# A change to a kernel

A Trainium2 kernel in Tile. Each change is traced through the code before it is run; then its result is given, and at the end why.

## The inputs

The reference program's inputs, by name, type and shape:

~~~text
L0_attn_x: float32 [8, 512, 128]
L0_attn_W_q: float32 [128, 128]
L0_attn_b_q: float32 [128]
L0_attn_W_k: float32 [128, 128]
L0_attn_b_k: float32 [128]
L0_attn_W_v: float32 [128, 128]
L0_attn_b_v: float32 [128]
L0_attn_W_o: float32 [128, 128]
L0_attn_b_o: float32 [128]
L0_attn_rel_k_table: float32 [5, 8]
L0_attn_rel_v_table: float32 [5, 8]
L0_ffn_Wqkv: float32 [6, 128, 3072]
L0_ffn_q_scale: float32 [6, 64]
L0_ffn_k_scale: float32 [6, 64]
L0_ffn_Wo: float32 [6, 1024, 128]
L0_ffn_ln_g: float32 [6, 128]
L0_ffn_ln_b: float32 [6, 128]
L0_ffn_W1: float32 [6, 128, 682]
L0_ffn_b1: float32 [6, 682]
L0_ffn_W2: float32 [6, 341, 128]
L0_ffn_b2: float32 [6, 128]
~~~

## The kernel

This version passes the check below.

~~~python
import math
from contextlib import ExitStack
import numpy as np
import concourse.bass as bass
import concourse.tile as tile
from concourse import mybir
from concourse._compat import with_exitstack
from concourse.masks import make_identity
F32 = mybir.dt.float32
F32R = mybir.dt.float32r
BF16 = mybir.dt.bfloat16
I32 = mybir.dt.int32
AF = mybir.ActivationFunctionType
ALU = mybir.AluOpType
AX = mybir.AxisListType
PSUM = bass.MemoryType.PSUM
P = 128
B, S, E = 8, 512, 128
NT = S // P
NEG = -1.0e30
AH, AD = 16, 8
VW = AH * (AD + 1) + 32 - (AD + 1)
INV = 1.0 / math.sqrt(AD)
PSA = (2, 3, 2)
GROUPS = (((0, 1, 2, 3),), ((0, 1), (2, 3)), ((0,), (1,), (2,), (3,)), ((0,), (1,), (2,), (3,)))
RING = 5
LAG = 4
READY = 13
ENG = dict(ou="A", qs="P", ks="P", mask="P", p6=9)
EARLY = ((6 * 44, 8, 9), (8 * 44 + 9, 2, 9))
DEPTH = 6
H, D = 16, 64
INNER = H * D
W = 32
ORDERS = (
    "p0 p1 v0 f s0 w2 + p2 f p3 q0 f f q1 s1 w2 k0 v1 w1 a0 r a1 w1 k1 v2 v3",
    "p0 s0 w2 p1 p2 v0 q0 f p3 f + f q1 s1 w2 k0 v1 w1 a0 r a1 w1 k1 v2 v3 f",
    "p0 p1 s0 w2 v0 v1 f p2 q0 q1 p3 s1 w2 k0 w1 + a0 r a1 w1 k1 v2 v3",
    "p0 p1 s0 w2 v0 f p2 q0 + q1 p3 v1 s1 w2 k0 w1 a0 r a1 w1 k1 v2 v3",
)
AHEAD = {17 - t: ("table", (t,)) for t in range(NT)}
AHEAD |= {28 - 3 * c: ("projection", (c,)) for c in range(4)}
PSB = (2, 6)
VAR = {'Z': '', 'N': '', 'C': '0', 'D': 0, 'hl': 'P', 'xl': 'P', 'fl': 'P', 'v': 'AAAA', 'q': 'AA', 'k': 'AA', 'pr': 'P', 'R5': 0, 'lo2': 'V'}
NW = P // W
QK_SCALE = 8.0
DFF = int(E * 4 * 2 / 3)
FCH = [(c, min(P, DFF - c)) for c in range(0, DFF, P)]
LN_EPS = 1e-5
LATE = ((slice(0, E // 2), 0), (slice(E // 2, E), 1))
RSQRT = float(0x5F3759DF)
def rsqrt(nc, y, x, t, s=None):
    v = nc.vector
    v.tensor_scalar(y.bitcast(I32), x.bitcast(I32), -0.5, RSQRT, ALU.mult, ALU.add)
    v.tensor_mul(t, x, y)
    v.tensor_mul(t, t, y)
    if s is None:
        v.scalar_tensor_tensor(t, t, -10 / 3, t, ALU.add, ALU.mult)
    else:
        v.tensor_scalar_add(s, t, -10 / 3)
        v.tensor_mul(t, t, s)
    v.scalar_tensor_tensor(y, t, 5.0, y, ALU.add, ALU.mult)
    v.tensor_mul(t, x, y)
    v.scalar_tensor_tensor(t, t, -0.5 * (3 / 8) ** 3, y, ALU.mult, ALU.mult)
    v.scalar_tensor_tensor(y, t, 1.5 * (3 / 8), y, ALU.add, ALU.mult)
@with_exitstack
def kernel_body(ctx: ExitStack, tc: tile.TileContext, i: dict, out: bass.AP):
    nc = tc.nc
    const = ctx.enter_context(tc.tile_pool(name="const", bufs=1))
    state = ctx.enter_context(tc.tile_pool(name="state", bufs=1))
    ident = const.tile([P, P], F32, name="ident")
    make_identity(nc, ident)
    ident_b = const.tile([P, P], BF16, name="ident_b")
    nc.vector.tensor_copy(ident_b, ident)
    xt = state.tile([P, B, S + 1], F32, name="xt")
    nc.vector.memset(xt[:, :, 0:1], 0.0)
    spare = {}
    layers = local_layers(tc, i, ident, ident_b, xt, out, spare)
    rel_attention(tc, i, ident, ident_b, xt, out, layers, spare)
    for _ in layers:
        pass
@with_exitstack
def rel_attention(ctx: ExitStack, tc, i, ident, ident_b, xt, out, layers, spare):
    nc = tc.nc
    next(layers)
    cp = ctx.enter_context(tc.tile_pool(name="a_const", bufs=1))
    p2 = ctx.enter_context(tc.tile_pool(name="a_p2", bufs=2))
    p6 = ctx.enter_context(tc.tile_pool(name="a_p6", bufs=ENG["p6"]))
    p9 = ctx.enter_context(tc.tile_pool(name="a_p9", bufs=9))
    ps_e = ctx.enter_context(tc.tile_pool(name="a_e", bufs=PSA[1], space=PSUM))
    ps_t = ctx.enter_context(tc.tile_pool(name="a_t", bufs=PSA[2], space=PSUM))
    ps_o = ctx.enter_context(tc.tile_pool(name="a_o", bufs=1, space=PSUM))
    spare["pool"] = ps_t
    before = ExitStack()
    bp = before.enter_context(tc.tile_pool(name="a_before", bufs=2, side="right"))
    ps_s = before.enter_context(tc.tile_pool(name="a_s", bufs=PSA[0], space=PSUM, side="right"))
    work = {}
    def rows(x, b):
        return x[b].rearrange("(t p) e -> p t e", p=P)
    def fetch(b):
        x = bp.tile([P, NT, E], F32, name="a_x", bufs=1)
        nc.sync.dma_start(out=x, in_=rows(i["x"], b))
        work[b] = {"x": x, "own": [], "v": [], "kv": [], "q": [], "p": {}}
    def fetch_again(b):
        x = work[b]["x"] = p2.tile([P, NT, E], F32, name="a_res", bufs=1)
        nc.sync.dma_start(out=x, in_=rows(i["x"], b))
        nc.gpsimd.tensor_add(x, x, bias["o"].unsqueeze(1).to_broadcast([P, NT, E]))
    fetch(0)
    weights = cp.tile([P, 4 * E], F32, name="a_weights")
    nc.scalar.dma_start(out=weights, in_=i["a_weights"])
    wqkv, wo = weights[:, : 3 * E], weights[:, 3 * E :]
    given = p2.tile([P, 4 * E + 6 * AD], F32, name="a_biases", tag="a_held", bufs=1)
    nc.sync.dma_start(out=given, in_=i["a_biases"].partition_broadcast(P))
    bias = {n: given[:, k * E : (k + 1) * E] for k, n in enumerate("qkvo")}
    for k, n in enumerate(("k0", "k1", "k2", "v0", "v1", "v2")):
        bias[n] = bp.tile([P, E], F32, name=f"a_bias_{n}", bufs=1)
        nc.gpsimd.tensor_add(
            bias[n].rearrange("p (h d) -> p h d", d=AD),
            bias[n[0]].rearrange("p (h d) -> p h d", d=AD),
            given[:, 4 * E + k * AD : 4 * E + (k + 1) * AD]
            .unsqueeze(1)
            .to_broadcast([P, AH, AD]),
        )
    masks = p2.tile([P, 2 * (P + 1) + 1], F32, name="a_masks", tag="a_res", bufs=1)
    nc.scalar.dma_start(out=masks, in_=i["a_masks"])
    mask_b = bp.tile([P, P + 1], BF16, name="a_mask_b", bufs=1)
    nc.gpsimd.tensor_copy(mask_b, masks[:, : P + 1])
    mask = bp.tile([P, S], F32, name="a_mask", bufs=1)
    nc.gpsimd.memset(mask, 0.0)
    nc.gpsimd.tensor_copy(mask[:, S - P - 1 :], masks[:, : P + 1])
    first = cp.tile([P, 1], F32, name="a_first")
    nc.gpsimd.tensor_copy(first, masks[:, 2 * (P + 1) :])
    kept = [n % RING for n in range(B * NT - 2, B * NT)]
    qz = [
        (cp if n in kept else bp).tile([P, 4, 4, P], F32R, name=f"a_qz{n}", bufs=1)
        for n in range(RING)
    ]
    kTs = [
        (cp if n == (B - 1) % 2 else bp).tile([P, 4, S], F32R, name=f"a_kT{n}", bufs=1)
        for n in range(2)
    ]
    qs, ks = [], []
    for n in range(2):
        t = bp.tile([P, AH, 32], F32, name=f"a_qs{n}", bufs=1)
        nc.gpsimd.memset(t[:, :, 3 * AD :], 0.0)
        qs.append(t)
    for n in range(2):
        t = bp.tile([P, AH, 32], F32, name=f"a_ks{n}", bufs=1)
        nc.gpsimd.memset(t[:, :, 3 * AD :], 0.0)
        nc.gpsimd.memset(t[:, :, 3 * AD : 3 * AD + 2], 1.0)
        ks.append(t)
    vs = [cp.tile([P, NT, VW], F32, name=f"a_v{n}") for n in range(2)]
    for n in "qo":
        kept = cp.tile([P, E], F32, name=f"a_bias_{n}")
        nc.gpsimd.tensor_copy(kept, bias[n])
        bias[n] = kept
    xT = bp.tile([P, S + 1], F32, name="a_xT", bufs=1)
    nc.gpsimd.memset(xT[:, 0:1], 0.0)
    zero = bp.tile([P, 1], F32, name="a_zero", bufs=1)
    nc.gpsimd.memset(zero, 0.0)
    def clear(n):
        for g in range(4):
            rows_of_g = qz[n][:, g].rearrange("p j q -> p (j q)")
            if n:
                nc.scalar.copy(rows_of_g, zero.to_broadcast([P, S]))
            else:
                nc.vector.memset(rows_of_g.bitcast(F32), 0.0)
    def clear_values():
        for v in vs:
            nc.gpsimd.memset(v, 0.0)
            nc.gpsimd.memset(v[:, :, AD : AH * (AD + 1) : AD + 1], 1.0)
    def of_head(v, t):
        return v[:, t, : AH * (AD + 1)].rearrange("p (h d) -> p h d", d=AD + 1)[:, :, 0:AD]
    def heads(t):
        return t.rearrange("p (h d) -> p h d", d=AD)
    def wide(t):
        return t.unsqueeze(2).to_broadcast([P, AH, AD])
    def twice(t):
        return heads(t).unsqueeze(2).to_broadcast([P, AH, 2, AD])
    def turn(src):
        tr = ps_t.tile([P, 4, P], F32, name="a_turn_ps", tag="t")
        for g in range(4):
            nc.tensor.transpose(
                tr[:, g, :], src[:, 4 * g : 4 * g + 4, :].rearrange("p h r -> p (h r)"), ident
            )
        return tr
    latest = {}
    def norm(b):
        x = work[b]["x"]
        bn = bp.tile([P, NT, 6], F32, name="a_bn")
        mv = bp.tile([P, NT, 2], F32, name="a_mv")
        for t in range(NT):
            stats = nc.vector.bn_stats(bn[:, t, :], x[:, t, :])
            if t == 0 and latest:
                tc.add_manual_dep(
                    stats.ins,
                    latest["maxima"].ins.name,
                    mybir.DependencyInfo(mybir.DependencyClass.NoSync, mybir.DependencyReason.DATA),
                    reason="maxima first",
                )
            nc.vector.bn_aggr(mv[:, t, :], bn[:, t, :])
        var = bp.tile([P, NT], F32, name="a_var")
        nc.vector.tensor_scalar_add(var, mv[:, :, 1], LN_EPS)
        rstd = bp.tile([P, NT], F32, name="a_rstd")
        rsqrt(nc, rstd, var, bp.tile([P, NT], F32, name="a_rt"))
        for t in range(NT):
            nc.vector.tensor_scalar(
                x[:, t, :], x[:, t, :], mv[:, t, 0:1], rstd[:, t : t + 1], ALU.subtract, ALU.mult
            )
    def turn_x(b):
        tr = ps_t.tile([P, NT, P], F32, name="a_xn_ps", tag="t")
        for t in range(NT):
            nc.tensor.transpose(tr[:, t, :], work[b]["x"][:, t, :], ident)
        nc.scalar.copy(xT[:, 1 : S + 1], tr.rearrange("p t q -> p (t q)"))
        for r, c in LATE:
            nc.scalar.copy(xt[r, b, c : c + S], tr[r])
    def project(b, t):
        w = work[b]
        ps = ps_t.tile([P, 3, E], F32, name="a_tok_ps", tag="t")
        nc.tensor.matmul(
            ps.rearrange("p a e -> p (a e)"),
            lhsT=xT[:, 1 + t * P : 1 + (t + 1) * P],
            rhs=wqkv,
            start=True,
            stop=True,
        )
        ps1 = ps_t.tile([P, 2, E], F32, name="a_tok1_ps", tag="t")
        nc.tensor.matmul(
            ps1.rearrange("p a e -> p (a e)"),
            lhsT=xT[:, t * P : (t + 1) * P],
            rhs=wqkv[:, E:],
            start=True,
            stop=True,
        )
        q = bp.tile([P, E], F32, name="a_q")
        nc.vector.tensor_add(q, ps[:, 0, :], bias["q"])
        k0 = bp.tile([P, E], F32, name="a_k0", bufs=1)
        nc.vector.tensor_add(k0, ps[:, 1, :], bias["k0"])
        kv = bp.tile([P, 2, E], F32, name="a_kv", bufs=4)
        nc.scalar.copy(kv, ps[:, 1:3, :])
        kv1 = bp.tile([P, 2, E], F32, name="a_kv1", bufs=4)
        nc.scalar.copy(kv1, ps1)
        w["kv"].append((kv, kv1))
        qr, kr = qs[t % 2], ks[t % 2]
        hi = qr[:, :, 0 : 2 * AD].rearrange("p h (a d) -> p h a d", a=2)
        nc.scalar.copy(hi.bitcast(F32R), twice(q))
        (nc.gpsimd if ENG["qs"]=="P" else nc.vector).tensor_sub(qr[:, :, 2 * AD : 3 * AD].bitcast(F32R), heads(q), qr[:, :, 0:AD])
        hi = kr[:, :, 0 : 4 * AD].rearrange("p h (a d) -> p h a d", a=4)[:, :, 0:3:2, :]
        nc.scalar.copy(hi.bitcast(F32R), twice(k0))
        (nc.gpsimd if ENG["ks"]=="P" else nc.vector).tensor_sub(kr[:, :, AD : 2 * AD].bitcast(F32R), heads(k0), kr[:, :, 0:AD])
        w["q"].append(q)
    def own(b, t):
        w = work[b]
        q, (kv, kv1) = w["q"][t], w["kv"][t]
        k1 = bp.tile([P, E], F32, name="a_k1", tag="a_k1", bufs=1)
        k2 = bp.tile([P, E], F32, name="a_k2", bufs=1)
        nc.gpsimd.tensor_add(k1, kv1[:, 0, :], bias["k1"])
        nc.gpsimd.tensor_add(k2, kv[:, 0, :], bias["k2"])
        s = p9.tile([P, 3, AH], F32, name="a_s", bufs=12)
        nc.gpsimd.tensor_mul(k1, k1, q)
        nc.gpsimd.tensor_mul(k2, k2, q)
        nc.vector.tensor_reduce(s[:, 1, :], heads(k1), AX.X, ALU.add)
        nc.vector.tensor_reduce(s[:, 2, :], heads(k2), AX.X, ALU.add)
        if t == 0:
            nc.vector.tensor_scalar_add(s[:, 1, :], s[:, 1, :], first)
        w["own"].append(s)
    def rows_of(b, t):
        return qz[(NT * b + t) % RING]
    def turn_q(b, t):
        q = bp.tile([P, 4, P], F32, name="a_qT", bufs=1)
        nc.scalar.copy(q.bitcast(F32R), turn(qs[t % 2]))
        for j in range(4):
            r = slice(32 * j, 32 * j + 32)
            nc.sync.dma_start(
                out=rows_of(b, t)[r, :, j, :].bitcast(F32), in_=q[r]
            )
    def turn_k(b, t):
        w = work[b]
        if t == 0:
            w["kT"] = kTs[b % 2]
        nc.scalar.copy(w["kT"][:, :, t * P : (t + 1) * P], turn(ks[t % 2]))
    def maxima(b, t, g):
        w = work[b]
        s = w["own"][t]
        n = (t + 1) * P
        m = {1: 4, 2: 2, 3: 1, 4: 1}[t + 1]
        first_key = max(t * P - 1, 0)
        width = n - first_key
        for j in range(0, 4, m):
            sc = ps_s.tile([P, S], F32, name="a_sc_ps")
            sc = sc[:, : m * n].rearrange("p (a k) -> p a k", a=m)
            if m > 1:
                nc.tensor.matmul(
                    sc[:, :, first_key:],
                    lhsT=ident_b,
                    rhs=mask_b[:, P + 1 - width :].unsqueeze(1).to_broadcast([P, m, width]),
                    start=True,
                    stop=False,
                    skip_group_check=True,
                )
            for a in range(m):
                nc.tensor.matmul(
                    sc[:, a, :],
                    lhsT=rows_of(b, t)[:, g, j + a, :],
                    rhs=w["kT"][:, g, :n],
                    start=m == 1,
                    stop=a == m - 1,
                    skip_group_check=True,
                )
            h = 4 * g + j
            if m > 1:
                latest["maxima"] = nc.vector.reduce_max(s[:, 0, h : h + m], sc, axis=AX.X)
            else:
                latest["maxima"] = nc.vector.tensor_tensor_reduce(
                    out=sc[:, 0, :],
                    in0=sc[:, 0, :],
                    in1=mask[:, S - n :],
                    scale=1.0,
                    scalar=-3.0e38,
                    op0=ALU.add,
                    op1=ALU.max,
                    accum_out=s[:, 0, h : h + 1],
                )
            yield
    def take_off(b, t):
        w = work[b]
        s = w["own"][t]
        nm = bp.tile([P, AH], F32, name="a_nm")
        nc.vector.tensor_reduce(
            nm, s.rearrange("p a h -> p h a"), AX.X, ALU.max, negate=True
        )
        parts = w["parts"] = bp.tile([P, 4, 2, 4], F32, name="a_parts")
        hi, lo = (parts[:, :, n, :].rearrange("p j g -> p g j") for n in range(2))
        of = nm.rearrange("p (g j) -> p g j", j=4)
        nc.vector.tensor_copy(hi.bitcast(F32R), of)
        nc.vector.tensor_sub(lo.bitcast(F32R), of, hi)
        s = s[:, 1:3, :]
        nc.gpsimd.tensor_add(s, s, nm.unsqueeze(1).to_broadcast([P, 2, AH]))
        nc.scalar.activation(s, s, AF.Exp, scale=INV)
    def turn_maxima(b, t):
        tr = ps_t.tile([32, P], F32, name="a_nm_ps", tag="t")
        nc.tensor.transpose(tr, work[b]["parts"].rearrange("p j r g -> p (j r g)"), ident)
        nmT = bp.tile([32, P], F32, name="a_nmT")
        nc.scalar.copy(nmT.bitcast(F32R), tr)
        for j in range(4):
            r = 32 * j + 3 * AD
            nc.sync.dma_start(
                out=rows_of(b, t)[r : r + 2, :, j, :].bitcast(F32),
                in_=nmT[8 * j : 8 * j + 8, :],
            )
    def value(b, t):
        w = work[b]
        kv, kv1 = w["kv"][t]
        nc.gpsimd.tensor_add(of_head(vs[b % 2], t), heads(kv[:, 1, :]), heads(bias["v0"]))
        v = p9.tile([P, E], F32, name="a_vo")
        v1 = bp.tile([P, E], F32, name="a_v1", tag="a_k1", bufs=1)
        s = w["own"][t]
        nc.gpsimd.tensor_add(v, kv1[:, 1, :], bias["v1"])
        nc.gpsimd.tensor_add(v1, kv[:, 1, :], bias["v2"])
        nc.gpsimd.tensor_mul(heads(v), heads(v), wide(s[:, 1, :]))
        nc.gpsimd.tensor_mul(heads(v1), heads(v1), wide(s[:, 2, :]))
        nc.gpsimd.tensor_add(v, v, v1)
        nc.gpsimd.tensor_add(s[:, 0, :], s[:, 1, :], s[:, 2, :])
        w["v"].append(v)
    def exponentials(b, t, g, c):
        w = work[b]
        ps = ps_e.tile([P, 4, P], F32, name="a_st_ps")
        nc.tensor.matmul(
            ps.rearrange("p j q -> p (j q)"),
            lhsT=w["kT"][:, g, c * P : (c + 1) * P],
            rhs=rows_of(b, t)[:, g].rearrange("p j q -> p (j q)"),
            start=True,
            stop=True,
        )
        pr = w["p"][t, g, c] = p6.tile([P, 4, P], F32, name="a_p")
        nc.scalar.activation(pr, ps, AF.Exp, scale=INV)
        n = {t: P, t - 1: 1}.get(c, 0)
        if n:
            nc.gpsimd.affine_select(
                out=pr[:, :, :n],
                in_=pr[:, :, :n],
                pattern=[[0, 4], [1, n]],
                compare_op=ALU.is_ge,
                fill=0.0,
                base=(t - c) * P - 2,
                channel_multiplier=-1,
            )
    def product(b, t, groups):
        w = work[b]
        if groups[0] == 0:
            w["o"] = ps_o.tile([P, 4, P], F32, name="a_o_ps")
        o = w["o"]
        for g in groups:
            for c in range(t + 1):
                pr = w["p"].pop((t, g, c))
                for j in range(4):
                    h = (4 * g + j) * (AD + 1)
                    nc.tensor.matmul(
                        o[32 * j : 32 * j + 32, g, :],
                        lhsT=vs[b % 2][:, c, h : h + 32],
                        rhs=pr[:, j, :],
                        start=c == 0,
                        stop=c == t,
                        skip_group_check=True,
                    )
        if groups[-1] == 3:
            w["sum"] = p2.tile([P, 4, P], F32, name="a_ou")
            nc.scalar.copy(w["sum"], o)
    def join(b, t):
        w = work[b]
        s, v = w["own"][t], w["v"][t]
        tr = ps_t.tile([P, 4, P], F32, name="a_ou_ps", tag="t")
        for g in range(4):
            nc.tensor.transpose(tr[:, g, :], w["sum"][:, g, :], ident)
        got = tr.rearrange("p g (h d) -> p (g h) d", d=32)
        rs = p2.tile([P, AH], F32, name="a_rs")
        nc.vector.tensor_add(rs, got[:, :, AD], s[:, 0, :])
        nc.vector.reciprocal(rs, rs)
        nc.vector.tensor_add(heads(v), got[:, :, 0:AD], heads(v))
        nc.gpsimd.tensor_mul(heads(v), heads(v), wide(rs))
    def turn_joined(b):
        w = work[b]
        tr = ps_t.tile([P, NT, P], F32, name="a_oT_ps", tag="t")
        for t in range(NT):
            nc.tensor.transpose(tr[:, t, :], w["v"][t], ident)
        w["oT"] = p2.tile([P, NT, P], F32, name="a_oT", tag="a_held", bufs=1)
        nc.scalar.copy(w["oT"], tr)
    def give(b):
        w = work.pop(b)
        y = ps_t.tile([P, NT, E], F32, name="a_y_ps", tag="t")
        for t in range(NT):
            nc.tensor.matmul(y[:, t, :], lhsT=w["oT"][:, t, :], rhs=wo, start=True, stop=True)
        x = w["x"]
        nc.vector.tensor_add(x, x, y)
        nc.sync.dma_start(out=rows(out, b), in_=x)
    units = 44
    starts = (0, 4, 12, 28, units)
    due, exps = {}, {}
    def at(u, step, *args):
        due.setdefault(u, []).append((step, args))
    e = 0
    for b in range(B):
        u = units * b
        if b:
            at(u - 40, fetch, b)
        at(u - 34, norm, b)
        at(u - 23, turn_x, b)
        for t in range(NT):
            v = u + starts[t]
            at(v - 19, project, b, t)
            at(v - 13, own, b, t)
            at(v - 12, turn_q, b, t)
            at(v - 9, turn_k, b, t)
            v = u + starts[t + 1]
            at(v - 1, take_off, b, t)
            at(v + 6, turn_maxima, b, t)
            at(v + 7, value, b, t)
            e = max(e, v + READY)
            for groups in GROUPS[t]:
                for g in groups:
                    for c in range(t + 1):
                        exps[e] = b, t, g, c
                        e += 1
                at(e - 1 + LAG, product, b, t, groups)
            at(e + 5, join, b, t)
            if t == 2:
                at(e, fetch_again, b)
        at(e + 8, turn_joined, b)
        at(e + 12, give, b)
    at(units * B + 8, before.close)
    for start, step, count in EARLY:
        for n in range(count):
            at(start + step * n, next, layers)
    for n, u in enumerate((-19, -15, -7, 0, 5)):
        at(u, clear, n)
    at(-8, clear_values)
    def maxima_of(b):
        for t in range(NT):
            for g in range(4):
                yield from maxima(b, t, g)
    maxs = iter(())
    with tc.manual_schedule(engines={nc.tensor.engine}):
        for u in range(min(due), max(due) + 1):
            if u in exps:
                exponentials(*exps[u])
            todo = due.get(u, [])
            for step, args in todo:
                if step is product:
                    step(*args)
            b, k = divmod(u, units)
            if k == 0 and 0 <= b < B:
                maxs = maxima_of(b)
            next(maxs, None)
            for step, args in todo:
                if step is not product:
                    step(*args)
def local_layers(tc, i, ident, ident_b, xt, out, spare):
    with ExitStack() as ctx:
        yield from steps_of_layers(ctx, tc, i, ident, ident_b, xt, out, spare)
def steps_of_layers(ctx, tc, i, ident, ident_b, xt, out, spare):
    nc = tc.nc
    def pool(name, bufs, **kw):
        return ctx.enter_context(tc.tile_pool(name=name, bufs=bufs, reuse_waits="tile", **kw))
    wp = pool("b_w", 2, side="right")
    w1p = pool("b_w1", 1, side="right")
    w3p = pool("b_w3", 3, side="right")
    last = {}
    def eng(c):
        return nc.gpsimd if c == "P" else nc.vector
    def ecopy(c):
        return nc.scalar.copy if c == "A" else nc.vector.tensor_copy
    def in_turn(step):
        ins = step.ins
        if "any" in last:
            tc.add_manual_dep(
                ins,
                last["any"].name,
                mybir.DependencyInfo(mybir.DependencyClass.NoSync, mybir.DependencyReason.DATA),
                reason="one table at a time",
            )
        last["any"] = ins
    def split(hi, lo, x, lo_engine=None):
        nc.scalar.copy(hi, x)
        (lo_engine or nc.vector).tensor_sub(lo, x, hi.bitcast(F32))
    def root_tile(n):
        x = spare["pool"].tile([P, 2, n], F32, name="root_ps", tag=spare.get("tag", "t"))
        return x[:, 0], x[:, 1]
    def product(ps, lhs, rhs):
        (ah, al), (bh, bl) = lhs, rhs
        nc.tensor.matmul(ps, lhsT=ah, rhs=bh, start=True, stop=False)
        nc.tensor.matmul(ps, lhsT=ah, rhs=bl, start=False, stop=False)
        nc.tensor.matmul(ps, lhsT=al, rhs=bh, start=False, stop=True)
    def load(l):
        w = {}
        w["1"] = [p2.tile([P, 2 * DFF], F32R, name=f"w1_{k}", bufs=1) for k in ("hi", "lo")]
        for c in range(0, 2 * DFF, DFF):
            raw = wp.tile([P, DFF], F32, name="w1", tag="raw", bufs=2)
            nc.sync.dma_start(out=raw, in_=i["W1"][l, :, c : c + DFF])
            split(*(x[:, c : c + DFF] for x in w["1"]), raw)
        if VAR["D"]:
            raw = wp.tile([P, len(FCH), E], F32, name="w2", tag="raw", bufs=2)
        else:
            raw = w["2f"] = p2.tile([P, len(FCH), E], F32, name="w2", bufs=1)
        if VAR["D"]: w["2"] = [p2.tile([P, len(FCH), E], F32R, name=f"w2_{k}", bufs=1) for k in ("hi", "lo")]
        for n, (c, m) in enumerate(FCH):
            nc.sync.dma_start(out=raw[:m, n, :], in_=i["W2"][l, c : c + m, :])
        for n, (c, m) in enumerate(FCH if VAR["D"] else ()):
            split(*(x[:m, n] for x in w["2"]), raw[:m, n])
        w["g"] = p2.tile([P, 3], F32, name="wg")
        for n, k in enumerate(("ln_g", "ln_b", "b2")):
            nc.sync.dma_start(out=w["g"][:, n : n + 1], in_=i[k][l].unsqueeze(1))
        w["b1"] = p2.tile([P, 2, len(FCH)], F32, name="wb1")
        for a in range(2):
            for n, (c, m) in enumerate(FCH):
                nc.sync.dma_start(
                    out=w["b1"][:m, a, n : n + 1],
                    in_=i["b1"][l, a * DFF + c : a * DFF + c + m].unsqueeze(1),
                )
        return w
    def load_scales(l):
        sc = by_turns[l % 2].tile([P, 4, D], F32, name="wsc")
        nc.sync.dma_start(
            out=sc.rearrange("p a d -> p (a d)"), in_=i["scales"][l].partition_broadcast(P)
        )
        return sc
    def load_table(l, t):
        if t == 0:
            scales[l] = load_scales(l)
        rot = by_turns[l % 2].tile([P, 4, D], F32, name=f"wrot{t}")
        nc.sync.dma_start(out=rot, in_=i["trig"][:, :, t])
        nc.gpsimd.tensor_mul(rot, rot, scales[l])
        tables[l, t] = rot
    def load_projection(l, c):
        raw = wp.tile([P, 512], F32, name="wqk_raw", tag="raw", bufs=2)
        nc.sync.dma_start(out=raw, in_=i["Wqk"][l, c])
        hi = by_turns[l % 2].tile([P, 512], F32R, name=f"wqk_hi{c}")
        lo = by_turns[l % 2].tile([P, 512], F32R, name=f"wqk_lo{c}")
        split(hi, lo, raw)
        projections.setdefault((l, c // 2), []).append((hi, lo))
    def load_values(l):
        joint[l] = []
        for m in range(2):
            wv = wp.tile([P, 2, 2, P], F32, name="wv_raw", tag="raw", bufs=2)
            nc.sync.dma_start(out=wv, in_=i["WvT"][l, m])
            wo = wp.tile([P, 2, 2, E], F32, name="wo_raw", tag="raw", bufs=2)
            nc.sync.dma_start(out=wo, in_=i["Wo"][l, m])
            if l == 0:
                yield
            hi = w3p.tile([P, 2, 4, E], F32R, name="wvo_hi")
            lo = w3p.tile([P, 2, 4, E], F32R, name="wvo_lo")
            joint[l] += [
                [x[:, j].rearrange("p g e -> p (g e)") for x in (hi, lo)] for j in range(2)
            ]
            banks = [
                spare["pool"].tile([P, 2, 2, P], F32, name="wvo_ps", tag=spare.get("tag", "t"))
                for _ in range(2)
            ]
            for j in range(2):
                for g in range(2):
                    for p, ps in enumerate(banks):
                        r = slice(D * p, D * p + D)
                        nc.tensor.matmul(
                            ps[:, j, g, :],
                            lhsT=wv[r, j, g, :],
                            rhs=wo[r, j, g, :],
                            start=True,
                            stop=True,
                        )
            for p, ps in enumerate(banks):
                split(hi[:, :, 2 * p : 2 * p + 2, :], lo[:, :, 2 * p : 2 * p + 2, :], ps)
            yield
            yield
    def shifted(b):
        hi = pq.tile([P, S], F32R, name="xs_hi")
        lo = pq.tile([P, S], F32R, name="xs_lo")
        split(hi, lo, xt[:, b, 0:S], eng(VAR["xl"]))
        return hi, lo
    def halves(xs, t):
        return [x[:, t * P : (t + 1) * P] for x in xs]
    def project(n, c):
        part, a = divmod(c, 2)
        l, b, t = tiles[n]
        if c == 0:
            ready[n] = {"ss": pq.tile([P, 2, H], F32, name="ss")}
        if a == 0:
            ready[n][part] = [
                pq.tile([P, H, 2, D // 2], F32, name="q", bufs=4),
                pq.tile([P, H, 2, D // 2], F32, name="rot", bufs=2),
                pq.tile([P, 2, H, D // 2], F32, name="sq"),
            ]
        q, v, sq = ready[n][part]
        xs, w, ss = streams[l, b], projections[l, part], ready[n]["ss"]
        cos, sin = (
            tables[l, t][:, 2 * part + m, :].rearrange("p (a d) -> p a d", a=2) for m in range(2)
        )
        def wide(x):
            return x.unsqueeze(1).to_broadcast([P, H, D // 2])
        ps = spare["qk"].tile([P, H, D // 2], F32, name="qk_ps", tag=spare.get("tag", "qk"))
        product(ps.rearrange("p h d -> p (h d)"), halves(xs, t), w[a])
        nc.vector.tensor_mul(q[:, :, a], ps, wide(cos[:, a, :]))
        nc.vector.tensor_mul(v[:, :, 1 - a], ps, wide(sin[:, 1 - a, :]))
        nc.scalar.activation(sq[:, a], ps, AF.Square)
        if a == 0:
            return
        adds = nc.vector if n < 2 else nc.gpsimd
        adds.tensor_add(q, q, v)
        if str(part) in VAR["C"]:
            nc.gpsimd.tensor_add(sq[:, 0], sq[:, 0], sq[:, 1])
            nc.vector.tensor_reduce(ss[:, part, :], sq[:, 0], AX.X, ALU.add)
        else:
            nc.vector.tensor_reduce(
                ss[:, part, :], sq.rearrange("p a h d -> p h a d"), AX.XY, ALU.add
            )
        ready[n][part] = q.rearrange("p h a d -> p h (a d)")
    def normalise(n):
        ss = ready[n]["ss"]
        x, t = root_tile(2 * H)
        r = pq.tile([P, 2, H], F32, name="rn")
        nc.vector.tensor_scalar_max(x, ss.rearrange("p m h -> p (m h)"), 1e-24)
        rsqrt(nc, r.rearrange("p m h -> p (m h)"), x, t, pq.tile([P, 2 * H], F32, name="rn_s"))
        for m in range(2):
            q = ready[n][m]
            scales_by = nc.vector if n < 2 else nc.gpsimd
            scales_by.tensor_mul(q, q, r[:, m, :].unsqueeze(2).to_broadcast([P, H, D]))
    def turn_q(n, c):
        if c == 0:
            turned[n] = {"q": p2.tile([P, H // 2, P], F32, name="qT")}
        turn(ready[n][0], c, turned[n]["q"], "q")
    def turn_k(n, c):
        t = tiles[n][2]
        turned[n]["k"] = keys[:, :, t * P : W + (t + 1) * P]
        turn(ready[n][1], c, turned[n]["k"][:, :, W : W + P], "k")
        if c == 1:
            del ready[n]
    def turn(q, c, dst, what):
        tr = ps_x.tile([P, 4, P], F32, name="qkT_ps", tag="x")
        for m in range(4):
            hp = 4 * c + m
            nc.tensor.transpose(
                tr[:, m, :], q[:, 2 * hp : 2 * hp + 2, :].rearrange("p h d -> p (h d)"), ident
            )
        ecopy(VAR[what][c])(dst[:, 4 * c : 4 * c + 4, :], tr)
    def scores(n, g):
        t = tiles[n][2]
        if g == 0:
            probs[n] = {
                "pr": p2.tile([P, 2, 2, NW, 2 * W], F32, name="pr", bufs=1),
                "mx": p2.tile([P, 2, 2, NW], F32, name="mx"),
                "sm": p2.tile([P, 2 * 2 * NW], F32, name="sm"),
            }
        pr, mx, sm = (probs[n][k] for k in ("pr", "mx", "sm"))
        qT, kT = turned[n]["q"], turned[n]["k"]
        mask = masks[:, 0 if t == 0 else 1].rearrange("p w k -> p (w k)")
        banks = [ps_sc.tile([P, NW, 2 * W], F32, name="sc_ps") for _ in range(2)]
        for ps in banks:
            nc.tensor.matmul(
                ps.rearrange("p w k -> p (w k)"),
                lhsT=ident_b,
                rhs=mask,
                start=True,
                stop=False,
                skip_group_check=True,
            )
        for w in range(NW):
            for j in range(4):
                for p, ps in enumerate(banks):
                    r = slice(D * p, D * p + D)
                    nc.tensor.matmul(
                        ps[32 * j : 32 * j + 32, w, :],
                        lhsT=qT[r, 4 * g + j, W * w : W * w + W],
                        rhs=kT[r, 4 * g + j, W * w : W * w + 2 * W],
                        start=False,
                        stop=w == NW - 1,
                        skip_group_check=True,
                    )
        for p, ps in enumerate(banks):
            nc.vector.tensor_reduce(mx[:, p, g], ps, AX.X, ALU.max, negate=True)
            for w in range(NW):
                m = (2 * p + g) * NW + w
                in_turn(
                    nc.scalar.activation(
                        pr[:, p, g, w, :],
                        ps[:, w, :],
                        AF.Exp,
                        bias=mx[:, p, g, w : w + 1],
                        accum_out=sm[:, m : m + 1],
                    ),
                )
        if g == 0:
            return
        del turned[n]
        flat = pr.rearrange("p a g w k -> p (a g w) k")
        nc.vector.reciprocal(sm, sm)
        eng(VAR["pr"]).tensor_mul(flat, flat, sm.unsqueeze(2).to_broadcast([P, 16, 2 * W]))
        pT = p2.tile([P, 2, 2, NW, 2, W], F32, name="pT", bufs=1)
        nc.vector.transpose(
            pT.rearrange("p a g w b q -> p (a g w b q)"), pr.rearrange("p a g w k -> p (a g w k)")
        )
        probs[n] = pT
    def values(n, j):
        l, b, t = tiles[n]
        if j == 0:
            valued[n] = [vp.tile([P, 2, 2, E], F32, name="vw") for _ in range(NW)]
        ps = ps_x.tile([P, 512], F32, name="v_ps", tag="x")
        product(ps, halves(streams[l, b], t), joint[l][j])
        v = p3.tile([P, 512], F32, name="v")
        ecopy(VAR['v'][j])(v, ps)
        for w in range(NW):
            nc.sync.dma_start(
                out=valued[n][w][32 * j : 32 * j + 32].rearrange("p a g e -> p (a g e)"),
                in_=v[W * w : W * w + W, :],
            )
    def attend(n, p):
        t, pT = tiles[n][2], probs[n]
        if p == 0:
            attended[n] = ps_x.tile([P, E], F32, name="y_ps", tag="x")
        y = attended[n]
        keys = [valued[n - 1][-1] if t else None, *valued[n]]
        for g in range(2):
            for half in range(2):
                for w in range(NW):
                    v = keys[w + half]
                    if v is None:
                        continue
                    nc.tensor.matmul(
                        y[W * w : W * w + W, :],
                        lhsT=pT[:, p, g, w, half, :],
                        rhs=v[:, p, g, :],
                        start=(p, g, half) == (0, 0, 0 if keys[w] is not None else 1),
                        stop=(p, g, half) == (1, 1, 1),
                    )
        if p == 0:
            return
        del probs[n]
        ys = p2.tile([P, E], F32, name="ys")
        nc.scalar.copy(ys, y)
        attended[n] = ys
    def add(n):
        l, b, t = tiles[n]
        yT = ps_x.tile([P, P], F32, name="yT_ps", tag="x")
        nc.tensor.transpose(yT, attended.pop(n), ident)
        for r, c in LATE:
            at = xt[r, b, c + t * P : c + (t + 1) * P]
            nc.vector.tensor_add(at, at, yT[r])
    def feed_forward(l, b, w):
        if l == DEPTH - 1:
            res = wp.tile([P, NT, E], F32, name="res", tag="raw", bufs=2)
            nc.sync.dma_start(out=res, in_=token_rows(b))
        xs = p1.tile([P, S], F32, name="fx")
        hi = p1.tile([P, S], F32R, name="fx_hi")
        lo = p1.tile([P, S], F32R, name="fx_lo", tag="fx_lo")
        split(hi, lo, xt[:, b, 0:S], eng(VAR["fl"]))
        yield
        mean = ps_x.tile([P, S], F32, name="mean_ps", tag="x")
        nc.tensor.matmul(mean, lhsT=ones, rhs=hi, start=True, stop=False)
        nc.tensor.matmul(mean, lhsT=ones, rhs=lo, start=False, stop=True)
        nc.vector.scalar_tensor_tensor(xs, mean, -1.0 / E, xt[:, b, 0:S], ALU.mult, ALU.add)
        sq = p1.tile([P, S], F32, name="fsq", tag="fx_lo")
        nc.scalar.activation(sq, xs, AF.Square)
        yield
        var = ps_x.tile([P, NT], F32, name="var_ps", tag="x")
        for t in range(NT):
            nc.tensor.matmul(
                var[:, t : t + 1],
                lhsT=sq[:, t * P : (t + 1) * P],
                rhs=mean_w[:, 0:1],
                start=True,
                stop=True,
            )
        ve, vt = root_tile(NT)
        nc.vector.tensor_scalar_add(ve, var, LN_EPS)
        rstd = p1.tile([P, NT], F32, name="rstd")
        rsqrt(nc, rstd, ve, vt, p1.tile([P, NT], F32, name="rstd_s"))
        parts = [p1.tile([P, NT], F32R, name=f"rstd_{n}") for n in ("hi", "lo")]
        nc.vector.tensor_copy(parts[0], rstd)
        nc.vector.tensor_sub(parts[1], rstd, parts[0].bitcast(F32))
        yield
        dg = [p3.tile([P, NT, P], F32R, name="dg", tag="h", bufs=3) for _ in range(2)]
        for n in range(2):
            nc.gpsimd.tensor_mul(
                dg[n],
                ident.unsqueeze(1).to_broadcast([P, NT, P]),
                parts[n].bitcast(F32).unsqueeze(2).to_broadcast([P, NT, P]),
            )
        wide = ps_x.tile([P, S], F32, name="rstd_ps", tag="x")
        for n in range(2):
            nc.tensor.matmul(
                wide,
                lhsT=ones,
                rhs=dg[n].rearrange("p t q -> p (t q)"),
                start=n == 0,
                stop=n == 1,
            )
        gain, bias = w["g"][:, 0:1], w["g"][:, 1:2]
        nc.vector.scalar_tensor_tensor(xs, xs, gain, wide, ALU.mult, ALU.mult)
        hi = p1.tile([P, S], F32R, name="fx_hi")
        lo = p1.tile([P, S], F32R, name="fx_lo", tag="fx_lo")
        nc.scalar.activation(hi, xs, AF.Identity, bias=bias)
        nc.vector.scalar_tensor_tensor(lo, xs, bias, hi.bitcast(F32), ALU.add, ALU.subtract)
        yield
        gates = []
        for n, (c, m) in enumerate(FCH):
            gate = ps_x.tile([P, S], F32, name="gate_ps", tag="x")
            product(gate[:m], [x[:, DFF + c : DFF + c + m] for x in w["1"]], (hi, lo))
            gates.append(gate)
        hidden = []
        for n, (c, m) in enumerate(FCH):
            h = p3.tile([P, S], F32, name="h", bufs=3)
            in_turn(
                nc.scalar.activation(
                    h[:m], gates[n][:m], AF.Gelu, bias=w["b1"][:m, 1, n : n + 1]
                ),
            )
            hidden.append(h)
        for n, (c, m) in enumerate(FCH):
            yield
            h = hidden[n]
            val = ps_x.tile([P, S], F32, name="val_ps", tag="x")
            product(val[:m], [x[:, c : c + m] for x in w["1"]], (hi, lo))
            nc.vector.scalar_tensor_tensor(
                h[:m], val[:m], w["b1"][:m, 0, n : n + 1], h[:m], ALU.add, ALU.mult
            )
            if not VAR["D"]:
                continue
            hh = p1.tile([P, S], F32R, name="hh", tag=("fx", "fsq", "fx_hi")[n])
            hl = p3.tile([P, S], F32R, name="hl", tag="h", bufs=4)
            split(hh[:m], hl[:m], h[:m], eng(VAR["hl"]))
            hidden[n] = (hh, hl)
        yield
        y = ps_x.tile([P, S], F32, name="f_ps", tag="x")
        for n, (c, m) in enumerate(() if VAR["D"] else FCH):
            nc.tensor.matmul(y, lhsT=w["2f"][:m, n, :], rhs=hidden[n][:m], start=n == 0, stop=n == len(FCH) - 1)
        for n, (c, m) in enumerate(FCH if VAR["D"] else ()):
            for k, (x, z) in enumerate(((0, 0), (0, 1), (1, 0))):
                nc.tensor.matmul(
                    y,
                    lhsT=w["2"][x][:m, n, :],
                    rhs=hidden[n][z][:m],
                    start=(n == 0 and k == 0),
                    stop=(n == len(FCH) - 1 and k == 2),
                )
        for r, c in LATE:
            at = xt[r, b, c : c + S]
            nc.vector.scalar_tensor_tensor(at, y[r], w["g"][r, 2:3], at, ALU.add, ALU.add)
        if l == DEPTH - 1:
            yield
            finish(b, res)
    def token_rows(b):
        return out[b].rearrange("(t p) e -> p t e", p=P)
    def finish(b, res):
        for r, c in LATE:
            tr = ps_x.tile([P, NT, E // 2], F32, name="fin_ps", tag="x")
            for t in range(NT):
                nc.tensor.transpose(
                    tr[:, t], xt[r, b, c + t * P : c + (t + 1) * P], ident[r, r]
                )
            nc.vector.tensor_add(res[:, :, r], res[:, :, r], tr)
        nc.sync.dma_start(out=token_rows(b), in_=res)
    tiles = [(l, b, t) for l in range(DEPTH) for b in range(B) for t in range(NT)]
    weights, scales, tables, projections, joint, streams = {}, {}, {}, {}, {}, {}
    by_turns = [w1p]
    ready, turned, probs, valued, attended = {}, {}, {}, {}, {}
    feeding, making = iter(()), iter(())
    def have(n):
        return 0 <= n < len(tiles)
    yield
    yield from load_values(0)
    for t in range(NT):
        load_table(0, t)
    yield
    for c in range(4):
        load_projection(0, c)
        if c % 2:
            yield
    first = ExitStack()
    spare["qk"] = first.enter_context(
        tc.tile_pool(name="b_qk", bufs=2, reuse_waits="tile", space=PSUM, side="right")
    )
    pq = pool("b_pq", 2, side="right")
    streams[0, 0] = shifted(0)
    yield
    for n in range(2):
        for c in range(4):
            project(n, c)
            if c == 3:
                normalise(n)
            yield
    by_turns.append(pool("b_w2", 1))
    cp = pool("b_const", 1)
    p1 = pool("b_p1", 1)
    p2 = pool("b_p2", 2)
    p3 = pool("b_p3", 3)
    vp = pool("b_vw", 9)
    first.close()
    ps_sc = pool("b_sc", PSB[0], space=PSUM)
    ps_x = pool("b_x", PSB[1], space=PSUM)
    spare.update(pool=ps_x, qk=ps_x, tag="x")
    mask_f = p1.tile([P, 2, NW, 2 * W], F32, name="mask_f", tag="fx_lo")
    nc.sync.dma_start(out=mask_f, in_=i["b_mask"])
    masks = cp.tile([P, 2, NW, 2 * W], BF16, name="masks")
    nc.vector.tensor_copy(masks, mask_f)
    keys = cp.tile([P, H // 2, W + S], F32, name="kT")
    nc.vector.memset(keys[:, :, 0:W], 0.0)
    ones = cp.tile([P, P], F32R, name="ones")
    nc.vector.memset(ones.bitcast(F32), 1.0)
    mean_w = cp.tile([P, 1], F32, name="mean_w")
    nc.vector.memset(mean_w, 1.0 / E)
    fetch_of = {"table": load_table, "projection": load_projection}
    with tc.manual_schedule(engines={nc.tensor.engine}):
        for n in range(-1, len(tiles) + 2):
            more = n > -1 and have(n + 2)
            if more:
                l, b, t = tiles[n + 2]
                if t == 0:
                    streams[l, b] = shifted(b)
            if n > -1 and have(n + 3) and tiles[n + 3][1:] == (0, 0):
                making = load_values(tiles[n + 3][0])
            l, left = divmod(n, B * NT)
            left = B * NT - left
            if n > -1 and left in AHEAD and l + 1 < DEPTH:
                step, args = AHEAD[left]
                fetch_of[step](l + 1, *args)
            for step in ORDERS[n % NT].split():
                kind, k = step[0], int(step[1:] or 0)
                if kind == "p" and more:
                    project(n + 2, k)
                    l, b, t = tiles[n + 2]
                elif kind == "r" and more:
                    normalise(n + 2)
                elif kind == "q" and have(n + 1):
                    turn_q(n + 1, k)
                elif kind == "k" and have(n + 1):
                    turn_k(n + 1, k)
                elif kind == "s" and have(n):
                    scores(n, k)
                elif kind == "v" and have(n):
                    values(n, k)
                elif kind == "a" and have(n - 1):
                    attend(n - 1, k)
                elif kind == "+" and have(n - 2):
                    add(n - 2)
                    l, b, t = tiles[n - 2]
                    if t == NT - 1:
                        if l not in weights:
                            weights[l] = load(l)
                        feeding = feed_forward(l, b, weights[l])
                elif kind == "f":
                    next(feeding, None)
                elif kind == "w":
                    if have(n + k) and tiles[n + k][1:] == (0, 0):
                        next(making, None)
        for _ in feeding:
            pass
def _constants():
    f = np.float32
    half = np.arange(0, D, 2, dtype=f)
    inv_freq = (f(1.0) / f(10000.0) ** (half / f(D))).astype(f)
    pos = np.arange(S, dtype=f)
    freqs = (pos[:, None] * inv_freq[None, :]).astype(f)
    base = ((half + f(0.4 * D)) / f(1.4 * D)).astype(np.float64)
    scale = base[None, :] ** ((pos - S // 2) / (W // 2)).astype(np.float64)[:, None]
    cos, sin = np.cos(freqs.astype(np.float64)), np.sin(freqs.astype(np.float64))
    both = lambda a, b: np.concatenate([a, b], -1)
    trig = np.stack(
        [
            both(cos * scale, cos * scale) * QK_SCALE,
            both(-sin * scale, sin * scale) * QK_SCALE,
            both(cos / scale, cos / scale),
            both(-sin / scale, sin / scale),
        ]
    )
    trig = trig.reshape(4, NT, P, D).transpose(2, 0, 1, 3).astype(f)
    i = np.arange(P)[:, None, None] % W
    w = np.arange(NW)[None, :, None]
    j = np.arange(2 * W)[None, None, :] - W
    band = (j > i) | (j < i - W) | (w < 0)
    start = band | ((w == 0) & (j < 0))
    b_mask = np.where(np.stack([start, band], 1), f(NEG), f(0.0)).astype(f)
    return trig, b_mask
def kernel(**inputs):
    import concourse.bacc as _bacc
    from concourse.bass_utils import run_bass_kernel_spmd as _run
    given = {k: np.ascontiguousarray(v) for k, v in inputs.items()}
    def side(*names):
        return np.concatenate([given[f"L0_attn_{n}"] for n in names], -1)
    trig, b_mask = _constants()
    q, k = np.arange(P)[:, None], np.arange(-1, P)[None, :]
    masked = [k > q - 2, q > np.arange(P + 1)[None, :] - 2, q == 0]
    arrays = {
        "x": given["L0_attn_x"],
        "a_weights": side("W_q", "W_k", "W_v", "W_o"),
        "a_biases": np.concatenate(
            [side("b_q", "b_k", "b_v", "b_o")]
            + [given[f"L0_attn_rel_{n}_table"][:3].reshape(-1) for n in "kv"]
        ),
        "a_masks": np.where(np.concatenate(masked, 1), np.float32(NEG), np.float32(0.0)),
        "trig": np.ascontiguousarray(trig),
        "b_mask": np.ascontiguousarray(b_mask),
    }
    for n in ("ln_g", "ln_b", "W1", "b1", "W2", "b2"):
        arrays[n] = given[f"L0_ffn_{n}"]
    scales = [given[f"L0_ffn_{n}_scale"] for n in "qk"]
    arrays["scales"] = np.concatenate(
        [x for s in scales for x in (s, s[:, D // 2 :], s[:, : D // 2])], -1
    )
    wqkv = given["L0_ffn_Wqkv"]
    qk = wqkv[:, :, : 2 * INNER].reshape(DEPTH, E, 2, H, 2, D // 2)
    arrays["Wqk"] = np.ascontiguousarray(
        qk.transpose(0, 2, 4, 1, 3, 5).reshape(DEPTH, 4, E, INNER // 2)
    )
    wv = wqkv[:, :, 2 * INNER :].reshape(DEPTH, E, 2, 2, 2, 2, D)
    arrays["WvT"] = np.ascontiguousarray(
        wv.transpose(0, 3, 5, 6, 4, 2, 1).reshape(DEPTH, 2, P, 2, 2, E)
    )
    wo = given["L0_ffn_Wo"].reshape(DEPTH, 2, 2, 2, 2, D, E)
    arrays["Wo"] = np.ascontiguousarray(
        wo.transpose(0, 2, 4, 5, 3, 1, 6).reshape(DEPTH, 2, P, 2, 2, E)
    )
    nc = _bacc.Bacc("TRN2", target_bir_lowering=False, num_devices=1)
    feeds, args = {}, {}
    for n, a in arrays.items():
        feeds[f"in_{n}"] = a
        args[n] = nc.dram_tensor(
            f"in_{n}", a.shape, mybir.dt.from_np(a.dtype), kind="ExternalInput"
        ).ap()
    out = nc.dram_tensor("out_0", (B, S, E), F32, kind="ExternalOutput").ap()
    with tile.TileContext(nc, schedule_with_timeline_sim=True) as tc:
        kernel_body(tc, args, out)
    r = _run(nc, [feeds], core_ids=[0])
    return r.results[0]["out_0"]
~~~

## The check

Each version is built for the chip and then run in the instruction-level simulator with its race detector on. The run must end, and the outputs must be finite and agree with the reference within bounds. A version can fail by a data race, a semaphore race, a deadlock, NaN or inf, wrong values, a read of memory that it has not written, or a refusal by the build. The simulator fills memory that was never written with NaN and refuses most reads of bytes that still belong to an earlier tile. Tile gives a tile its slot at its first write; tiles of one tag take their slots in the order in which the code first writes them, while other ready work may be reordered; a deadlock over slots is found when the kernel is built.

## Change 1, to the kernel above

~~~diff
--- before.py
+++ after.py
@@ -74,6 +74,7 @@
     nc.vector.tensor_copy(ident_b, ident)
     xt = state.tile([P, B, S + 1], F32, name="xt")
     nc.vector.memset(xt[:, :, 0:1], 0.0)
+    nc.vector.memset(xt[: E // 2, :, S:], 0.0)
     spare = {}
     layers = local_layers(tc, i, ident, ident_b, xt, out, spare)
     rel_attention(tc, i, ident, ident_b, xt, out, layers, spare)
@@ -109,8 +110,10 @@
     weights = cp.tile([P, 4 * E], F32, name="a_weights")
     nc.scalar.dma_start(out=weights, in_=i["a_weights"])
     wqkv, wo = weights[:, : 3 * E], weights[:, 3 * E :]
-    given = p2.tile([P, 4 * E + 6 * AD], F32, name="a_biases", tag="a_held", bufs=1)
-    nc.sync.dma_start(out=given, in_=i["a_biases"].partition_broadcast(P))
+    given = p2.tile([P, 5 * E + 6 * AD], F32, name="a_biases", tag="a_held", bufs=1)
+    size = 4 * E + 6 * AD
+    nc.sync.dma_start(out=given[:, :size], in_=i["a_biases"].partition_broadcast(P))
+    nc.sync.dma_start(out=given[:, size:], in_=i["b2"][DEPTH - 1].partition_broadcast(P))
     bias = {n: given[:, k * E : (k + 1) * E] for k, n in enumerate("qkvo")}
     for k, n in enumerate(("k0", "k1", "k2", "v0", "v1", "v2")):
         bias[n] = bp.tile([P, E], F32, name=f"a_bias_{n}", bufs=1)
@@ -150,10 +153,10 @@
         nc.gpsimd.memset(t[:, :, 3 * AD : 3 * AD + 2], 1.0)
         ks.append(t)
     vs = [cp.tile([P, NT, VW], F32, name=f"a_v{n}") for n in range(2)]
-    for n in "qo":
-        kept = cp.tile([P, E], F32, name=f"a_bias_{n}")
-        nc.gpsimd.tensor_copy(kept, bias[n])
-        bias[n] = kept
+    kept = {n: cp.tile([P, E], F32, name=f"a_bias_{n}") for n in "qo"}
+    nc.gpsimd.tensor_copy(kept["q"], bias["q"])
+    nc.gpsimd.tensor_add(kept["o"], bias["o"], given[:, size:])
+    bias |= kept
     xT = bp.tile([P, S + 1], F32, name="a_xT", bufs=1)
     nc.gpsimd.memset(xT[:, 0:1], 0.0)
     zero = bp.tile([P, 1], F32, name="a_zero", bufs=1)
@@ -867,6 +870,9 @@
             split(hh[:m], hl[:m], h[:m], eng(VAR["hl"]))
             hidden[n] = (hh, hl)
         yield
+        if l == DEPTH - 1:
+            finish(b, hidden, w["2f"], res)
+            return
         y = ps_x.tile([P, S], F32, name="f_ps", tag="x")
         for n, (c, m) in enumerate(() if VAR["D"] else FCH):
             nc.tensor.matmul(y, lhsT=w["2f"][:m, n, :], rhs=hidden[n][:m], start=n == 0, stop=n == len(FCH) - 1)
@@ -882,19 +888,30 @@
         for r, c in LATE:
             at = xt[r, b, c : c + S]
             nc.vector.scalar_tensor_tensor(at, y[r], w["g"][r, 2:3], at, ALU.add, ALU.add)
-        if l == DEPTH - 1:
-            yield
-            finish(b, res)
     def token_rows(b):
         return out[b].rearrange("(t p) e -> p t e", p=P)
-    def finish(b, res):
-        for r, c in LATE:
-            tr = ps_x.tile([P, NT, E // 2], F32, name="fin_ps", tag="x")
-            for t in range(NT):
-                nc.tensor.transpose(
-                    tr[:, t], xt[r, b, c + t * P : c + (t + 1) * P], ident[r, r]
+    def finish(b, hidden, w, res):
+        y = ps_x.tile([P, NT, E], F32, name="fin_ps", tag="x")
+        for t in range(NT):
+            for n, (c, m) in enumerate(FCH):
+                nc.tensor.matmul(
+                    y[:, t, :],
+                    lhsT=hidden[n][:m, t * P : (t + 1) * P],
+                    rhs=w[:m, n, :],
+                    start=n == 0,
+                    stop=False,
+                    skip_group_check=True,
                 )
-            nc.vector.tensor_add(res[:, :, r], res[:, :, r], tr)
+            for r, c in LATE:
+                nc.tensor.matmul(
+                    y[:, t, r],
+                    lhsT=xt[:, b, c + t * P : c + (t + 1) * P],
+                    rhs=ident[:, r],
+                    start=False,
+                    stop=True,
+                    skip_group_check=True,
+                )
+        nc.vector.tensor_add(res, res, y)
         nc.sync.dma_start(out=token_rows(b), in_=res)
     tiles = [(l, b, t) for l in range(DEPTH) for b in range(B) for t in range(NT)]
     weights, scales, tables, projections, joint, streams = {}, {}, {}, {}, {}, {}
~~~

### Trace

**Step 1. The hunks in order.**
- Hunk 1 adds a VectorE memset of `xt[: E // 2, :, S:]`: partitions 0-63, all 8 batches, column 512.
- Hunk 2 widens `given` (tag `a_held`, bufs 1) from 560 to 688 fp32 columns. Two sync DMAs fill it: `[:, :560]` from `a_biases`, `[:, 560:]` from `b2[5]`.
- Hunk 3 makes the kept `o` bias the sum `bias["o"] + given[:, size:]`, on GpSimd.
- Hunk 4 calls `finish(b, hidden, w["2f"], res)` in layer 5 and returns before `f_ps`.
- Hunk 5 drops the last `yield`. It rewrites `finish` as one `[P, 4, 128]` PSUM tile of tag `x`, with five matmuls per `t`, one add and the store.

**Step 2. The new lhsT reads of `xt`.** `LATE` is `((0:64, 0), (64:128, 1))`. `turn_x` writes `xt[r, b, c : c + S]`: partitions 0-63 get columns 0-511, partitions 64-127 get columns 1-512. The new operand `xt[:, b, c + t * P : c + (t + 1) * P]` spans all 128 partitions.
- c=0, t=0 reads columns 0-127. On partitions 64-127, column 0 comes from `memset(xt[:, :, 0:1], 0.0)`.
- c=1, t=1 reads columns 129-256, written by `turn_x` on both halves.
- c=1, t=3 reads columns 385-512. `turn_x` never writes column 512 on partitions 0-63.

Is that column unwritten? Hunk 1 writes exactly those bytes. The last index, 512, lies inside `S + 1` = 513. The memset's VectorE neighbours are another memset of different bytes and single-input work, and Tile orders it before the TensorE read.

**Step 3. What the identity matmuls compute.** The result is `out[tok, j] = sum_k xt[k, c + tP + tok] * ident[k, r][j]`. For r=0:64 this selects k=j, giving features 0-63 at column `tP + tok`. For r=64:128 it selects k=64+j at column `1 + tP + tok`. Both match the layout of step 2 and the slices of the removed transposes. The other 64 rows are finite values times 0. Shapes are lhsT [128,128], rhs [128,64] and out `y[:, t, r]` [128,64], all fp32, SBUF in and PSUM out.

**Step 4. The W2 matmuls.** `DFF` = int(341.33) = 341, so `FCH` = (0,128), (128,128), (256,85). The old form was `lhsT=w["2f"][:m, n, :]`, `rhs=hidden[n][:m]`, giving [E, S]. The new form swaps them: lhsT [m,128 tokens], rhs [m,128], out [128 tokens, E]. With `VAR["D"]` = 0, `hidden[n]` is the plain F32 tile `h` and `w["2f"]` exists as F32. For n=2 only rows 0-84 are read. These are the rows `h[:m]` and `raw[:m, n, :]` wrote. Both operands start at partition 0, as does the output.

**Step 5. The written-bits in the shared bank.** `y` holds 4 × 128 × 4 B = 2048 B per partition, one bank. The Trainium skill's page "PSUM — Partial Sum Buffer" states that a first matmul clears the bits, not the data, of the whole bank on the quadrants written. It also states that matmuls complete in program order, and it warns that with two groups open at once in one bank and quadrant, the second's start clears the first's bits, so the first's next matmul without a start overwrites its partial sum.
- t=0: n=0 starts, clears the bank, writes columns 0-127 and sets their bits. n=1 and n=2 add. The identity matmuls add onto 0-63 and 64-127.
- t=1: the start clears the bits of 0-127, whose sums are complete, and the data stay. Columns 128-255 follow the same sequence.
- t=3: the same on columns 384-511, then VectorE reads all 512.

Could the start of t=1 fall before the last add of t=0? The calls to `next(feeding, None)` and the trailing `for _ in feeding` both sit inside `tc.manual_schedule(engines={nc.tensor.engine})`, so TensorE takes the written order. No matmul without a start touches columns whose bits were cleared after their own start. `stop=True` appears twice per `t`, on disjoint halves. That page gives the last flag no effect, and `skip_group_check=True` stands on all five matmuls. All of them use the full row range of the array from row 0, so no two row tiles share the bank.

**Step 6. Where `b2[5]` goes.** The old last layer did `at + y[r] + w["g"][r, 2:3]`, then transposed and added to `res`. The early return skips that line, so the `b2` term must arrive elsewhere. `fetch_again` adds `bias["o"]` to `x`, `give` stores `x + y` to `out`, and `res` is loaded from `token_rows(b)`. So `b2[5]` enters each token row once, along the feature axis.

Does it leak into the layers? `xt` is filled in `turn_x` from the tile of `fetch`, not from `a_res`. `bias["o"]` has no other reader after `bias |= kept`. The total is `res_old + b2 + xt + hidden·W2`, equal to the old sum up to fp32 rounding order.

**Step 7. `given` and the tag `a_held`.** `4 * E + 6 * AD` = 560, and 688 − 560 = 128 = E, the length of `b2[5]`. The two DMAs write disjoint columns. The table slices end at 512 + 48 = 560 and are unchanged. The tile grows from 2240 B to 2752 B. The other tile of the tag, `a_oT`, is 2048 B, so the slot grows by 512 B per partition. The full SBUF total cannot be formed from the lines with confidence, and the growth is small. `kept["o"]` is written by a GpSimd add with three SBUF operands, traced before the schedule loop. That frees `given` long before the first `a_oT` needs the slot. The name `kept` was last used as a list in the `qz` comprehension, which has already run.

**Step 8. Yields and slots.** Layer 5 formerly took 9 calls of `next`: four early yields, three in the value loop, one before `f_ps`, one before `finish`. It now takes 8, with `finish` in the 8th, the call where `f_ps` used to be allocated. The `f` steps between two hand-overs number 2 (ORDERS[1] after `+`), 0, 1, 2 and 2 (ORDERS[1] before `+`), which gives 7 if the last string has no trailing one. ORDERS[1] ends in `v3 f`, so after `+` it has 2, and before `+` it has `f` twice; ORDERS[0] has `f`, `f`, `f f`, which is 4, not 2. The total is 2+0+1+4+2 = 9, and 8 calls fit.

One `x` tile replaces `f_ps` at the same point and the two `fin_ps` tiles vanish, so demand on the 6 slots falls. The `h` slots are released by these matmuls at the same step as before. `res` is released one step earlier. The removed update of `xt` had only the removed transposes as readers in layer 5. `xt` batch b is complete, since `add` for t=3 precedes the creation of `feeding`.

**Step 9. The final add.** `tensor_add(res, res, y)` has matching [P,4,128] shapes and one PSUM input. Tile places it after the last matmul into that bank and before the store.

**Step 10. Weighing.** No step reached a failure. The riskiest new access is the c=1, t=3 read of column 512 on partitions 0-63, closed by `nc.vector.memset(xt[: E // 2, :, S:], 0.0)`. Next come the four groups in one bank, closed by the manual TensorE order. The remaining risk is the 512 B of growth, whose margin is not formed here. The version is expected to pass.

Verdict before the run: it passes the check (chance of passing: 85 in 100).

### Result

The version passed the check. It also gave the right result on a Trainium2 chip.

## Why change 1 passed

A near version failed with a data race:

~~~text
PsumBankConflict: PSUM bank conflict (core 0): PE WRITE(fin_ps_55826) and the earlier PE WRITE(fin_ps_55826) both use PSUM bank 2, partitions 0-31, and nothing orders them: the earlier instruction is PE instruction #28561 and engine PE is only synchronized with PE instructions through #28505. PSUM collision: two Tensor Engine matmuls from different row tiles (stationary operands at SBUF partitions 0 and 64, tiling mode 64x128) write the same PSUM bank quadrant (partitions 0-127 and 0-127) without ordering. The PE array runs different row tiles of one tiling mode concurrently; on trn2 this is NRT error 1004 (PSUM_COLLISION) at 4 or more fp32 columns per matmul and silently wrong sums at 1-2 c [cut]
~~~

From that version to this one:

~~~diff
--- before.py
+++ after.py
@@ -75,4 +75,5 @@
     xt = state.tile([P, B, S + 1], F32, name="xt")
     nc.vector.memset(xt[:, :, 0:1], 0.0)
+    nc.vector.memset(xt[: E // 2, :, S:], 0.0)
     spare = {}
     layers = local_layers(tc, i, ident, ident_b, xt, out, spare)
@@ -111,5 +112,7 @@
     wqkv, wo = weights[:, : 3 * E], weights[:, 3 * E :]
     given = p2.tile([P, 5 * E + 6 * AD], F32, name="a_biases", tag="a_held", bufs=1)
-    nc.sync.dma_start(out=given, in_=i["a_biases"].partition_broadcast(P))
+    size = 4 * E + 6 * AD
+    nc.sync.dma_start(out=given[:, :size], in_=i["a_biases"].partition_broadcast(P))
+    nc.sync.dma_start(out=given[:, size:], in_=i["b2"][DEPTH - 1].partition_broadcast(P))
     bias = {n: given[:, k * E : (k + 1) * E] for k, n in enumerate("qkvo")}
     for k, n in enumerate(("k0", "k1", "k2", "v0", "v1", "v2")):
@@ -153,5 +156,5 @@
     kept = {n: cp.tile([P, E], F32, name=f"a_bias_{n}") for n in "qo"}
     nc.gpsimd.tensor_copy(kept["q"], bias["q"])
-    nc.gpsimd.tensor_add(kept["o"], bias["o"], given[:, 4 * E + 6 * AD :])
+    nc.gpsimd.tensor_add(kept["o"], bias["o"], given[:, size:])
     bias |= kept
     xT = bp.tile([P, S + 1], F32, name="a_xT", bufs=1)
@@ -903,6 +906,6 @@
                 nc.tensor.matmul(
                     y[:, t, r],
-                    lhsT=xt[r, b, c + t * P : c + (t + 1) * P],
-                    rhs=ident[r, r],
+                    lhsT=xt[:, b, c + t * P : c + (t + 1) * P],
+                    rhs=ident[:, r],
                     start=False,
                     stop=True,
@@ -1047,5 +1050,4 @@
             [side("b_q", "b_k", "b_v", "b_o")]
             + [given[f"L0_attn_rel_{n}_table"][:3].reshape(-1) for n in "kv"]
-            + [given["L0_ffn_b2"][-1]]
         ),
         "a_masks": np.where(np.concatenate(masked, 1), np.float32(NEG), np.float32(0.0)),
~~~

The place most open to a fault is the pair of identity matmuls in `finish`, which add both halves of `xt` into the single bank of `fin_ps`. The near version wrote them as `lhsT=xt[r, b, ...]` with `rhs=ident[r, r]`. With `LATE` that puts one stationary operand at partition 0 and the other at partition 64, each 64 rows deep. The message names this: two writers of `fin_ps_55826` from different row tiles, partitions 0 and 64, tiling mode 64x128, unordered, in bank 2. The rule comes from the message and from the Trainium skill's page "PSUM — Partial Sum Buffer": different row tiles must not use one bank at once, and disjoint columns give no protection.

This version uses `lhsT=xt[:, b, ...]` and `rhs=ident[:, r]`. Both operands start at partition 0 and span 128 rows, and the W2 matmuls also start at partition 0, so the bank has one row tile. The wider read takes in column 512 on partitions 0-63 (c=1, t=3, columns 385-512), which `turn_x` does not write. `nc.vector.memset(xt[: E // 2, :, S:], 0.0)` fills it; the near version lacked that line but did not read those bytes, and no run with the wide read and without the line is shown.

The original kernel also read `xt[r, ...]` with `ident[r, r]`, but allocated `fin_ps` inside the `LATE` loop, one tile per half. The chip run gave the right result.

The trace in hindsight. The forecast was right. Step 5 decided it by finding every operand starting at partition 0, so one row tile writes the bank; step 2 closed the read of column 512. Step 5's "All of them use the full row range" is false: the n=2 matmul uses 85 rows (341 − 256), though its start at 0 keeps the conclusion. Step 8's "gives 7" is false: so is its corrected total of 9, since ORDERS[2] holds one `f` and the strings give 2+1+1+4+2 = 10. Its count of calls is also one short: nine yields put the old `finish` in the 10th call of `next`, and eight yields put the new one in the 9th, which fits within the 10. Step 10 omitted the row-tile collision from its ranking, the fault the near version met. The result settles the 512 B growth that step 7 left without a total.

To carry over. When a change merges several PSUM outputs into one tile, list the start partition and row count of the stationary operand of each matmul into that bank, since two row tiles of one tiling mode must not write the same PSUM bank quadrant unordered. When an operand is widened to all 128 partitions, find the writer of each newly read column.
